# A change to a kernel

A Trainium2 kernel in raw Bass. Each change is traced through the code before it is run; then its result is given, and at the end why.

## The inputs

From the reference program:

~~~python
kernel_name = 'mk_decoder_preln_d2_seqx_r8_209ff1'
~~~

The reference program's inputs, by name, type and shape:

~~~text
x: float32 [64, 128, 128]
ctx_1024: float32 [64, 77, 128]
fside_BxSxS2_0: float32 [64, 128, 77]
mask_BxSxS2_ik1: int32 [64, 128, 77]
L0_attn_w_q: float32 [128, 128]
L0_attn_w_k: float32 [128, 128]
L0_attn_w_v: float32 [128, 128]
L0_attn_w_o: float32 [128, 128]
L0_xattn_wq_k: float32 [128, 128]
L0_xattn_wq_b: float32 [128]
L0_xattn_wk_k: float32 [128, 128]
L0_xattn_wk_b: float32 [128]
L0_xattn_wv_k: float32 [128, 128]
L0_xattn_wv_b: float32 [128]
L0_xattn_wo_k: float32 [128, 128]
L0_xattn_wo_b: float32 [128]
L0_ffn_gate_w: float32 [512, 128]
L0_ffn_up_w: float32 [512, 128]
L0_ffn_down_w: float32 [128, 512]
L0_ffn_s_in: float32 [1]
L0_ffn_s_in_down: float32 [1]
L1_attn_Wk: float32 [128, 128]
L1_attn_bk: float32 [128]
L1_attn_Wq: float32 [128, 128]
L1_attn_bq: float32 [128]
L1_attn_Wv: float32 [128, 128]
L1_attn_bv: float32 [128]
L1_attn_Wp: float32 [128, 128]
L1_attn_bp: float32 [128]
L1_xattn_qkv_w: float32 [384, 128]
L1_xattn_qkv_b: float32 [384]
L1_xattn_sa_out_w: float32 [128, 128]
L1_xattn_sa_out_b: float32 [128]
L1_xattn_in_proj_w: float32 [384, 128]
L1_xattn_in_proj_b: float32 [384]
L1_xattn_mha_out_w: float32 [128, 128]
L1_xattn_mha_out_b: float32 [128]
L1_xattn_lin1_w: float32 [512, 128]
L1_xattn_lin1_b: float32 [512]
L1_xattn_lin2_w: float32 [128, 512]
L1_xattn_lin2_b: float32 [128]
L1_xattn_ln1_g: float32 [128]
L1_xattn_ln1_b: float32 [128]
L1_xattn_ln2_g: float32 [128]
L1_xattn_ln2_b: float32 [128]
L1_xattn_ln3_g: float32 [128]
L1_xattn_ln3_b: float32 [128]
L1_ffn_router_w: float32 [128, 8]
L1_ffn_router_b: float32 [8]
L1_ffn_w_c_fc: float32 [8, 128, 512]
L1_ffn_b_c_fc: float32 [8, 1, 512]
L1_ffn_w_gate: float32 [8, 128, 512]
L1_ffn_b_gate: float32 [8, 1, 512]
L1_ffn_w_c_proj: float32 [8, 512, 128]
L1_ffn_b_c_proj: float32 [8, 1, 128]
~~~

## The kernel

This version passes the check below. Parts that the changes do not touch are left out, as marked.

~~~python
from contextlib import ExitStack, contextmanager
import numpy as np
import concourse.bass as bass
from concourse import mybir
ALU = mybir.AluOpType
ACT = mybir.ActivationFunctionType
F32 = mybir.dt.float32
BF16 = mybir.dt.bfloat16
F16 = mybir.dt.float16
I32 = mybir.dt.int32
U32 = mybir.dt.uint32
AX_X = mybir.AxisListType.X
N_EXPERT = 8
CAPACITY = 38
P = 128
# ... lines 16 to 45 left out
        before, self.nc.sbuf_base = self.nc.sbuf_base, address
# ... lines 47 to 52 left out
class Stage:
    def __init__(self, core, name, place, before):
        self.core, self.name, self.place, self.before = core, name, place, before
# ... lines 56 to 63 left out
    def begin(self, engine):
        for sem in self.from_one:
            engine.sem_inc(sem, 1)
        engine.sem_inc(self.core.opened, 1)
    def enter(self, engine):
        self.before.over(engine)
        engine.wait_ge(self.core.opened, self.place)
# ... lines 71 to 92 left out
    def link(self, engine, ins, n=1):
# ... lines 94 to 104 left out
        ins = dve.scalar_tensor_tensor(out=y, in0=t, scalar=1.5, in1=y, op0=ALU.add, op1=ALU.mult)
        link(ins) if step < 2 else chain.last(dve, ins)
class LayerNorm:
    def __init__(self, stage, prefix):
        core = self.core = stage.core
# ... lines 110 to 116 left out
    def statistics(self, dve, i, source):
# ... lines 118 to 136 left out
    def centre(self, dve, i, s, u, gain, done):
        dve.wait_ge(self.mv_done, i + UNIT * (s + 1))
        for b in range(QUAD):
            ins = dve.scalar_tensor_tensor(out=u[:, b, :], in0=u[:, b, :], scalar=self.mv[s][:, b, 0:1], in1=gain,
# ... lines 141 to 163 left out
def quad_cols(core, q, b=0, n=1):
# ... lines 165 to 191 left out
class QuadNorm:
    def __init__(self, stage, prefix):
        core = self.core = stage.core
# ... lines 195 to 201 left out
    def statistics(self, dve, q, source):
# ... lines 203 to 222 left out
def l0_attention(core, psum, before):
# ... lines 224 to 236 left out
    sem = sems(stage, "xn xnT_ps xnT qk_ps v_ps v_evac qk_evac sq ss qk_n hi lo parts kqT_ps kqT s_ps "
# ... lines 238 to 240 left out
    xnT = [core.sb(f"a0_xnT{s}", [P, QUAD * P]) for s in range(2)]
# ... lines 242 to 259 left out
    K_BANK = (ODD, EVEN, ODD, EVEN)
# ... lines 261 to 267 left out
    def vector(dve):
        def statistics(q):
# ... lines 270 to 273 left out
            ln.statistics(dve, q, lambda b: quad_cols(core, q, b))
        def normalise(q, c):
# ... lines 276 to 325 left out
        def run(after):
            stage.enter(dve)
            def segment(c, h, p, l):
                if l:
                    statistics(l)
                elif h:
                    stage.wait_x(dve, 2)
                    dve.wait_ge(core.opened, 2)
                    after["statistics"](0)
                elif c:
                    after["statistics"](1)
# ... lines 337 to 350 left out
                if l:
                    normalise(l, c)
# ... lines 353 to 367 left out
                elif not c and not h:
# ... lines 369 to 383 left out
            statistics(first)
            blank(dve, 0, sem["zeros"])
            normalise(first, None)
# ... lines 387 to 389 left out
        return dict(run=run)
    def gpsimd(pool):
# ... lines 392 to 405 left out
        def run(after):
            stage.enter(pool)
            def segment(c, h, p, l):
# ... lines 409 to 416 left out
                elif h:
                    pool.wait_ge(core.opened, 2)
                    after["roots"](0)
                elif c:
                    after["roots"](1)
# ... lines 422 to 429 left out
        return dict(run=run)
    def scalar(act):
# ... lines 432 to 442 left out
        def input_copy(q, c):
# ... lines 444 to 446 left out
            act.copy(xnT[q.s][:], psum[:, EVEN, :]).then_inc(sem["xnT"], UNIT)
        def queries_copy(q, k):
            act.wait_ge(sem["qk_ps"], q.at + UNIT // 2 * (k + 1))
            act.wait_ge(sem["qk_n"], q.at)
            act.copy(qk[:, 2 * k:2 * k + 2, :].rearrange("p b c -> p (b c)"),
                     psum[:, EVEN, :]).then_inc(sem["qk_evac"], UNIT // 2)
# ... lines 453 to 459 left out
        def run(after):
            stage.enter(act)
            def segment(c, h, p, l):
                if h:
                    queries_copy(h, 1)
# ... lines 465 to 471 left out
                if p and not c:
                    after["input"]()
                    after["normalise"](1, (0, 1))
# ... lines 475 to 483 left out
                elif h:
                    act.wait_ge(core.opened, 2)
                    after["normalise"](0, (0, 1))
                elif c:
# ... lines 488 to 495 left out
                if l:
                    queries_copy(l, 0)
                elif h:
                    after["normalise"](0, (2, 3))
                elif c:
# ... lines 501 to 507 left out
            queries_copy(first, 0)
            segments(act, N_QUADS, segment)
        return dict(run=run)
    def tensor(pe):
        def turn_input(q):
            pe.wait_ge(sem["xn"], q.at + UNIT)
            for b in range(QUAD):
                ins = pe.transpose(psum[:, EVEN, b * P:(b + 1) * P], xn[q.s][:, b, :], core.ident)
            ins.then_inc(sem["xnT_ps"], UNIT)
        def queries(q, k):
            if k == 0:
                pe.wait_ge(sem["xnT"], q.at + UNIT)
            else:
                pe.wait_ge(sem["qk_evac"], q.at + UNIT // 2)
            for b in (2 * k, 2 * k + 1):
                ins = pe.matmul(psum[:, EVEN, (b % 2) * 2 * C:(b % 2 + 1) * 2 * C], xnT[q.s][:, b * P:(b + 1) * P],
                                core.w["l0_qkT"][:], start=True, stop=True)
            ins.then_inc(sem["qk_ps"], UNIT // 2)
        def values_in(q):
            for b in range(QUAD):
                ins = pe.matmul(psum[:, ODD, b * C:(b + 1) * C], xnT[q.s][:, b * P:(b + 1) * P],
                                core.w["l0_qkvT"][:, 2 * C:3 * C], start=True, stop=True)
            ins.then_inc(sem["v_ps"], UNIT)
        def keys(q, n):
            pe.wait_ge(sem["parts"], q.at + UNIT)
            bank = psum[:, K_BANK[n], :].bitcast(F16)
            for w in range(2):
                for g in range(JH):
                    at = (n * JH + g) * P
                    ins = pe.transpose(bank[:, (w * JH + g) * P:(w * JH + g + 1) * P],
# ... lines 538 to 583 left out
        def run(after):
            stage.enter(pe)
            def segment(c, h, p, l):
# ... lines 587 to 608 left out
                if l:
# ... lines 610 to 613 left out
                    turn_input(l)
                elif c and not h:
                    pe.wait_ge(core.opened, 2)
# ... lines 617 to 627 left out
                if p:
                    if h:
                        pe.wait_ge(sem["v_evac"], h.at + UNIT)
                    elif c:
# ... lines 632 to 637 left out
                elif c and not h:
# ... lines 639 to 656 left out
                if h:
                    if l:
                        pe.wait_ge(sem["qk_evac"], l.at + UNIT)
                    elif c:
# ... lines 661 to 664 left out
                elif c:
                    after["input"]()
            first = Quad(1, 0)
            turn_input(first)
# ... lines 669 to 671 left out
        return dict(run=run)
# ... lines 673 to 722 left out
def prepare(core, psum, inp):
    nc = core.nc
    core.w, core.b = {}, {}
# ... lines 726 to 730 left out
    core.ident, core.turn, core.until = tables["ident"], tables["turn"], tables["until"]
    core.cos_k, core.sin_k, core.cos_q, core.sin_q = (tables[n] for n in ("cos_k", "sin_k", "cos_q", "sin_q"))
    core.slot, core.expert = tables["slot"], tables["expert"]
    core.head_mask = {8: tables["mask8"], 16: tables["mask16"]}
    core.minus_half = core.sb("minus_half", [P, QUAD * 32])
    core.ident16 = core.sb("ident16", [P, P], BF16)
    core.ident_half = core.sb("ident_half", [P, P], F16)
    core.ones16 = core.sb("ones16", [P, P], BF16)
    core.one = core.sb("one", [P, 1])
    core.until16 = core.sb("until16", [P, P], BF16)
    core.ones = core.sb("ones", [P, P])
    core.far = core.sb("far", [P, P // 2], F16)
    core.bo_rows = core.sb("bo_rows", [P, C], BF16)
    core.kbias_cols = core.sb("kbias_cols", [P, 4])
    core.kbias2_cols = core.sb("kbias2_cols", [P, 2])
    core.bvo_rows = core.sb("bvo_rows", [P, C], BF16)
    core.lin1_bias = core.sb("lin1_bias", [P, 4])
    n_blocks = len(TRANSPOSED)
    wT = core.sb("wT", [P, n_blocks * P])
    for name in dict.fromkeys(t[0] for t in TRANSPOSED):
        at = [k for k, t in enumerate(TRANSPOSED) if t[0] == name]
        core.w[name] = wT[:, at[0] * P:(at[-1] + 1) * P]
    for name in DIRECT:
        core.w[name] = core.sb(f"w_{name}", [P, C])
    core.w["router"] = core.sb("w_router", [P, N_EXPERT])
    for name in ("l1a_qJ", "l1a_kJ", "l1a_vp", "x_vo", "x_q"):
        core.w[name] = core.sb(f"w_{name}", [P, C])
# ... lines 758 to 760 left out
        core.b[name] = core.sb(f"b_{name}", [P, n])
    for name in ("l1a_bvp", "x_bvo", "x_plus2", "x_plus3"):
        core.b[name] = core.sb(f"b_{name}", [P, C])
    core.bias_col = core.sb("bias_col", [P, P])
    core.bias_at, at = {}, 0
    for name, _, n in BIAS_ROWS:
        core.bias_at[name] = at
        at += n
    n_rows = at
    core.rot_bias = core.sb("rot_bias", [P, 2])
    core.scaled_bias = core.sb("scaled_bias", [P, 2])
    core.wq16 = core.sb("wq16", [P, 12 * P], BF16)
    core.alpha = core.sb("alpha", [P, 3])
    core.free = nc.sbuf_base
# ... lines 775 to 798 left out
    for k, (_, src, r, c0) in enumerate(TRANSPOSED):
# ... lines 800 to 802 left out
        elif src == "L1_xattn_lin1_w":
# ... lines 804 to 812 left out
    w_loads.append((core.w["router"][:], inp["L1_ffn_router_w"]))
# ... lines 814 to 1012 left out
def l0_cross(core, psum, before, inp, late, early):
# ... lines 1014 to 1021 left out
    sem = sems(stage, "xn xnT_ps xnT q_ps qT ctxT_ps ctxT kT_ps kexp v_ps v neg s_ps max sub exp sum rden gated "
# ... lines 1023 to 1037 left out
    xn, xnT = sb("xn", [P, QUAD, C]), sb("xnT", [P, QUAD * P])
# ... lines 1039 to 1065 left out
    def tensor(pe):
        def turn_input(q):
            pe.wait_ge(sem["xn"], q.at + UNIT)
            pe.wait_ge(sem["kexp"], q.at + UNIT)
            for b in range(QUAD):
                ins = pe.transpose(psum[:, MISC, b * P:(b + 1) * P], xn[:, b, :], core.ident)
            ins.then_inc(sem["xnT_ps"], UNIT)
        def queries(q, p):
            pe.wait_ge(sem["xnT"], q.at + UNIT)
# ... lines 1075 to 1078 left out
            pe.matmul(psum[:, MISC, :], core.w["l0x_q"][:], xnT[:], start=True, stop=True).then_inc(sem["q_ps"], UNIT)
# ... lines 1080 to 1090 left out
        def values_in(q):
            pe.wait_ge(sem["xnT"], q.at + UNIT)
# ... lines 1093 to 1146 left out
        def run(after):
            def segment(c, h, p, l):
# ... lines 1149 to 1190 left out
                if l:
                    turn_input(l)
# ... lines 1193 to 1198 left out
            turn_input(second)
# ... lines 1200 to 1204 left out
        return dict(run=run, context=lead_context, keys=lambda: keys(first), input=lambda: turn_input(first),
                    values=lambda: values_in(first), queries=lambda: queries(first, None))
    def scalar(act):
# ... lines 1208 to 1221 left out
        def input_copy(q, c):
# ... lines 1223 to 1225 left out
            act.copy(xnT[:], psum[:, MISC, :]).then_inc(sem["xnT"], UNIT)
        def queries_copy(q, p):
            act.wait_ge(sem["q_ps"], q.at + UNIT)
            if p:
                act.wait_ge(sem["s_ps"], p.at + UNIT)
            act.activation(qT[q.s][:], psum[:, MISC, :], ACT.Identity, bias=core.scaled_bias[:, 0:1],
                           scale=float(DH) ** -0.5).then_inc(sem["qT"], UNIT)
        def normalise(q, two):
# ... lines 1234 to 1243 left out
        def turned(q, n, chunks, before):
            for j in chunks:
                act.wait_ge(sem["pT_ps"], q.at + UB * n + j + 1)
                if j % 2 == 0 and (n >= 2 or before):
                    act.wait_ge(sem["pv_ps"], q.at + UB * (n - 2) + j + 2)
                act.copy(pT[0:NCTX, n % 2, j, :], psum[0:NCTX, TURN + j % 2, :]).then_inc(sem["pT"], 1)
# ... lines 1250 to 1253 left out
        def run(after):
            def segment(c, h, p, l):
                if p:
                    turned(p, 2, (2, 3), True)
                if h:
                    keys_copy(h, (0, 1), p)
                if p:
                    turned(p, 3, (0, 1), True)
                if h:
                    keys_copy(h, (2, 3), p)
                if p:
                    turned(p, 3, (2, 3), True)
                if h:
                    input_copy(h, c)
                if l:
                    normalise(l, (0, 1))
# ... lines 1270 to 1273 left out
                if c:
                    turned(c, 0, (0, 1), p)
                    exp(c, 2)
                    turned(c, 0, (2, 3), p)
                if h:
                    queries_copy(h, p)
                if c:
                    turned(c, 1, (0, 1), p)
                    exp(c, 3)
                    turned(c, 1, (2, 3), p)
                if l:
                    context_copy(l, h)
                    normalise(l, (2, 3))
                if c:
                    turned(c, 2, (0, 1), p)
                if h:
                    exp(h, 0)
            queries_copy(first, None)
            context_copy(second, first)
            normalise(second, (2, 3))
# ... lines 1294 to 1296 left out
        return dict(run=run, normalise=lambda n, two: normalise(quads[n], two),
                    context=lambda: context_copy(first, None), keys=lambda two: keys_copy(first, two, None),
                    input=lambda: input_copy(first, None))
    def gpsimd(pool):
# ... lines 1301 to 1308 left out
        def weights(q, n):
            pool.wait_ge(sem["gated"], q.at + UB * (n + 1))
            pool.wait_ge(sem["rden"], q.at + UB * (n + 1))
            g = heads(gated[:, n % 2, :])
            pool.tensor_tensor(g, g, bc(rden[:, n % 2, :], 2, NCTX), ALU.mult).then_inc(sem["weighted"], UB)
        def roots(q, before):
            pool.wait_ge(sem["mean"], q.at + UNIT)
            pool.tensor_scalar(ve[q.s][:], mv[q.s][:, :, 1], LN_EPS, None, ALU.add).then_inc(sem["ve"], UNIT)
            pool.tensor_scalar(lower[q.s][:], mv[q.s][:, :, 0], -1.0, None, ALU.mult)
            if before:
                pool.wait_ge(sem["xn"], before.at + UNIT)
            pool.wait_ge(sem["ve"], q.at + UNIT)
            pool.tensor_tensor(rstd[q.s][:], ve[q.s][:], core.minus_half[:, 0:QUAD], ALU.pow).then_inc(sem["rstd"], UNIT)
            pool.wait_ge(sem["rstd"], q.at + UNIT)
            pool.tensor_tensor(shift[q.s][:], lower[q.s][:], rstd[q.s][:], ALU.mult).then_inc(sem["shift"], UNIT)
        def run(after):
            def segment(c, h, p, l):
                if p:
                    weights(p, 0)
                    for n in range(1, QUAD):
                        gates(p, n, True)
                        weights(p, n)
                if l:
                    roots(l, c)
# ... lines 1333 to 1339 left out
        return dict(run=run, roots=lambda n: roots(quads[n], None), blank=blank)
    def vector(dve):
        def statistics(q, c):
# ... lines 1343 to 1388 left out
        def run(after):
            def segment(c, h, p, l):
                if l:
                    statistics(l, c)
# ... lines 1393 to 1430 left out
        return dict(run=run, statistics=lambda n: statistics(quads[n], None), masks=lambda n: masks(quads[n], None),
# ... lines 1432 to 1435 left out
def l0_ffn(core, psum, before, inp):
    nc = core.nc
    FF = 512
# ... lines 1439 to 1470 left out
    GATE_BANK, UP_BANK, TURN_BANK, DOWN_BANK, SMALL_BANK, X_ABS_BANK, ABS_BANK = range(7)
# ... lines 1472 to 1478 left out
    turned = lambda k: psum[:, TURN_BANK, :].bitcast(BF16)[:, k * FF:(k + 1) * FF]
# ... lines 1480 to 1484 left out
    def tensor(pe):
        def turn_input(q):
            pe.wait_ge(sem["xq"], q.at + UNIT)
            for b in range(QUAD):
                ins = pe.transpose(turned(0)[:, b * P:(b + 1) * P], xq[:, b * C:(b + 1) * C], core.ident16[:])
            ins.then_inc(sem["xqT_ps"], UNIT)
# ... lines 1491 to 1498 left out
        def turn_hidden(q, b):
            pe.wait_ge(sem[f"hq{b // 2}"], q.at + UNIT)
            for k in range(NF):
                at = (b % 2) * FF + k * P
                ins = pe.transpose(turned(0)[:, k * P:(k + 1) * P], hq[:, b // 2, at:at + P], core.ident16[:])
# ... lines 1504 to 1510 left out
        def run(after):
            stage.enter(pe)
            def segment(p, c, h, l, m):
# ... lines 1514 to 1538 left out
                if m:
                    if c:
                        pe.wait_ge(sem["hqT"], c.at + UNIT)
                    elif l:
                        pe.wait_ge(sem["xqT"], l.at + UNIT)
                    turn_input(m)
# ... lines 1545 to 1562 left out
        return dict(run=run)
    def scalar(act):
        def normalise(q, k):
# ... lines 1566 to 1577 left out
        def input_copy(q):
# ... lines 1579 to 1581 left out
            act.copy(xqT[:], turned(0)).then_inc(sem["xqT"], UNIT)
# ... lines 1583 to 1590 left out
        def hidden_copy(q, b):
            act.wait_ge(sem[f"hqT_ps{b // 2}"], q.at + UNIT // 2 * (b % 2 + 1))
            act.wait_ge(sem[f"down_ps{(b + 2) % QUAD}"], q.at + (UNIT if b >= 2 else 0))
            act.copy(hqT[:, b % 2, :], turned(0)).then_inc(sem["hqT"], UB)
        def run(after):
            stage.enter(act)
            def segment(p, c, h, l, m):
                if p:
                    hidden_copy(p, 0)
# ... lines 1600 to 1603 left out
                if p:
                    hidden_copy(p, 1)
                if h:
                    gate_silu(h, 2)
                if m:
                    normalise(m, 0)
                if h:
                    gate_silu(h, 3)
                if m:
                    normalise(m, 1)
                if c:
                    hidden_grid(c, 1)
                if p:
                    hidden_copy(p, 2)
                    hidden_copy(p, 3)
# ... lines 1619 to 1624 left out
        return dict(run=run)
    def gpsimd(pool):
        def roots(q):
            pool.wait_ge(sem["mean"], q.at + UNIT)
            pool.tensor_scalar(ve[q.s][:], mv[q.s][:, :, 1], LN_EPS, None, ALU.add).then_inc(sem["ve"], UNIT)
            pool.tensor_scalar(lower[q.s][:], mv[q.s][:, :, 0], -1.0, None, ALU.mult)
            pool.wait_ge(sem["xn"], q.at)
            pool.wait_ge(sem["ve"], q.at + UNIT)
            pool.tensor_tensor(rstd[q.s][:], ve[q.s][:], core.minus_half[:, 0:QUAD], ALU.pow).then_inc(sem["rstd"], UNIT)
            pool.wait_ge(sem["rstd"], q.at + UNIT)
            pool.tensor_tensor(shift[q.s][:], lower[q.s][:], rstd[q.s][:], ALU.mult).then_inc(sem["shift"], UNIT)
# ... lines 1636 to 1661 left out
        def run(after):
            stage.enter(pool)
            def segment(p, c, h, l, m):
# ... lines 1665 to 1670 left out
                if m:
                    roots(m)
# ... lines 1673 to 1685 left out
        return dict(run=run)
    def vector(dve):
        def statistics(q):
# ... lines 1689 to 1765 left out
        def run(after):
            stage.enter(dve)
            def segment(p, c, h, l, m):
                if p:
                    hidden_round(p, 1)
                if m:
                    statistics(m)
# ... lines 1773 to 1803 left out
        return dict(run=run)
# ... lines 1805 to 1807 left out
def l1_attention(core, psum, before):
# ... lines 1809 to 1811 left out
    sem = sems(stage, "stats mean ve rstd shift xn_lo xn_hi xnT_ps xnT z0_ps z1_ps z2_ps z3_ps z0 z1 z2 z3 sin_k sin_q "
# ... lines 1813 to 1818 left out
    xn, xnT = sb("xn", [P, QUAD, C]), pair("xnT", [P, QUAD * P])
# ... lines 1820 to 1829 left out
    def tensor(pe):
        def turn_input(q):
            pe.wait_ge(sem["xn_lo"], q.at + UNIT)
            pe.wait_ge(sem["xn_hi"], q.at + UNIT)
            pe.wait_ge(sem["xnT"], q.at)
            for b in range(QUAD):
                ins = pe.transpose(psum[:, IN_BANK, b * P:(b + 1) * P], xn[:, b, :], core.ident)
            ins.then_inc(sem["xnT_ps"], UNIT)
        def project(q, j):
            if j == 0:
                pe.wait_ge(sem["xnT"], q.at + UNIT)
            pe.wait_ge(sem[f"z{j}"], q.at)
            pe.matmul(psum[:, Z_BANK + j, :], core.w[WEIGHTS[j]][:], xnT[q.s][:], start=True,
                      stop=True).then_inc(sem[f"z{j}_ps"], UNIT)
        def values_in(q):
            pe.wait_ge(sem["vp"], q.at)
            for b in range(QUAD):
                ins = pe.matmul(psum[:, VALUE_BANK, b * C:(b + 1) * C], xnT[q.s][:, b * P:(b + 1) * P],
# ... lines 1848 to 1865 left out
        def run(after):
            stage.enter(pe)
            def segment(p, c, h, l, m):
# ... lines 1869 to 1871 left out
                if l:
                    turn_input(l)
# ... lines 1874 to 1882 left out
        return dict(run=run)
    def scalar(act):
        def turned(q, j, dst, ready, used):
            act.wait_ge(sem[ready], q.at + UNIT)
            act.wait_ge(sem[used], q.at)
            act.activation(dst[:], z_bank(j), ACT.Identity, bias=BIASES[j]).then_inc(sem[f"z{j}"], UNIT)
        def input_copy(q, c):
# ... lines 1890 to 1892 left out
            act.copy(xnT[q.s][:], psum[:, IN_BANK, :]).then_inc(sem["xnT"], UNIT)
# ... lines 1894 to 1909 left out
        def run(after):
            stage.enter(act)
            def segment(p, c, h, l, m):
                if p:
                    softplus(p)
                if h:
                    turned(h, 1, k_turned, "z1_ps", "rot_k")
                if l:
                    input_copy(l, c)
                if h:
                    turned(h, 3, q_turned, "z3_ps", "rot_q")
# ... lines 1921 to 1925 left out
        return dict(run=run)
    def gpsimd(pool):
        def roots(q):
            pool.wait_ge(sem["mean"], q.at + UNIT)
            pool.tensor_scalar(ve[q.s][:], mv[q.s][:, :, 1], LN_EPS, None, ALU.add).then_inc(sem["ve"], UNIT)
            pool.tensor_scalar(lower[q.s][:], mv[q.s][:, :, 0], -1.0, None, ALU.mult)
            pool.wait_ge(sem["xn_lo"], q.at)
            pool.wait_ge(sem["xn_hi"], q.at)
            pool.wait_ge(sem["ve"], q.at + UNIT)
            pool.tensor_tensor(rstd[q.s][:], ve[q.s][:], core.minus_half[:, 0:QUAD], ALU.pow).then_inc(sem["rstd"], UNIT)
            pool.wait_ge(sem["rstd"], q.at + UNIT)
            pool.tensor_tensor(shift[q.s][:], lower[q.s][:], rstd[q.s][:], ALU.mult).then_inc(sem["shift"], UNIT)
# ... lines 1938 to 1949 left out
        def run(after):
            stage.enter(pool)
            def segment(p, c, h, l, m):
                if c:
                    add_bias(c)
                if m:
                    roots(m)
# ... lines 1957 to 1962 left out
        return dict(run=run)
    def vector(dve):
        def statistics(q, h):
# ... lines 1966 to 1999 left out
        def weights(q):
            dve.wait_ge(sem["ln"], q.at + UNIT)
            dve.wait_ge(sem["o_ps"], q.at)
            dve.scalar_tensor_tensor(out=wt[:].rearrange("p b t -> p (b t)"), in0=psum[:, W_BANK, :], scalar=0.0,
                                     in1=ab[:], op0=ALU.max, op1=ALU.add).then_inc(sem["w"], UNIT)
# ... lines 2005 to 2009 left out
        def run(after):
            stage.enter(dve)
            def segment(p, c, h, l, m):
                if m:
                    statistics(m, h)
# ... lines 2015 to 2022 left out
                if p:
                    weights(p)
# ... lines 2025 to 2032 left out
        return dict(run=run)
# ... lines 2034 to 2036 left out
def l1_cross(core, psum, before, inp):
# ... lines 2038 to 2085 left out
    def tensor(pe):
        def turn(q, bank, src, ready, done):
            pe.wait_ge(ready, q.at + UNIT)
            for b in range(QUAD):
                ins = pe.transpose(psum[:, bank, b * P:(b + 1) * P], src[:, b, :], core.ident)
# ... lines 2091 to 2106 left out
        def turn_input(q):
            turn(q, INPUT_BANK, z[0], sem["z0"], sem["tT_ps"])
# ... lines 2109 to 2171 left out
        def run(after):
            stage.enter(pe)
            def segment(c, h, p, l):
                if h:
                    if p:
                        pe.wait_ge(sem["u2"], p.at + UNIT)
                    elif c:
# ... lines 2179 to 2182 left out
                        pe.wait_ge(sem["u3"], p.at)
                        pe.wait_ge(sem["pT"], p.at + UNIT)
                    else:
                        pe.wait_ge(sem["ctxT"], h.at + UNIT)
                    turn_context(l)
                if p:
                    if h:
# ... lines 2190 to 2200 stand in the diff
                    pe.wait_ge(sem["tT"], h.at + UNIT)
                    values_in(h)
                if p:
                    if c:
                        pe.wait_ge(sem["sub"], c.at + UNIT)
                    else:
                        pe.wait_ge(sem["hT"], p.at)
# ... lines 2208 to 2223 left out
                    turn_weights(c, 0, 2)
                    pe.wait_ge(sem["pT"], c.at + 4)
                    turn_weights(c, 0, 3)
                if p:
                    hidden(p, 2)
                    hidden(p, 3)
                if h:
# ... lines 2231 to 2237 stand in the diff
                if c:
                    if h:
                        pe.wait_ge(sem["v"], h.at + UNIT)
                    else:
                        pe.wait_ge(sem["yT"], p.at + UNIT)
                    values(c, 0, 0)
                    values(c, 0, 1)
                    values(c, 0, 2)
                    values(c, 0, 3)
                    pe.wait_ge(sem["pT"], c.at + 6)
                    turn_weights(c, 1, 0)
                    pe.wait_ge(sem["pT"], c.at + 8)
                    turn_weights(c, 1, 1)
                if h:
# ... lines 2252 to 2258 stand in the diff
                    pe.wait_ge(sem["pT"], c.at + 12)
                    turn_weights(c, 1, 3)
                if h:
                    if p:
                        pe.wait_ge(sem["hT"], p.at + UNIT)
                    elif c:
# ... lines 2265 to 2273 left out
                        pe.wait_ge(sem["pT"], c.at + 14)
                    else:
                        pe.wait_ge(sem["kexp"], h.at + UNIT)
                    keys(l)
                if c:
                    if h:
# ... lines 2280 to 2286 stand in the diff
                if h:
                    pe.wait_ge(sem["sub"], h.at + 8)
                    scores(h, 1)
                if p:
                    if c:
                        pe.wait_ge(sem["pT"], c.at + UNIT)
# ... lines 2293 to 2297 left out
                if l:
# ... lines 2299 to 2302 left out
                    turn_input(l)
# ... lines 2304 to 2312 left out
            turn_input(first)
            segments(pe, N_QUADS, segment)
        return dict(run=run)
    def scalar(act):
        def evacuate(q, dst, bank, ready, used, done):
            act.wait_ge(ready, q.at + UNIT)
            act.wait_ge(used, q.at)
            act.copy(dst[:], psum[:, bank, :]).then_inc(done, UNIT)
# ... lines 2321 to 2334 left out
        def first_copy(q):
            evacuate(q, zT[1], FIRST_BANK, sem["z1T_ps"], sem["q_ps"], sem["z1T"])
        def queries_copy(q, before):
            act.wait_ge(sem["q_ps"], q.at + UNIT)
            if before:
                act.wait_ge(sem["s_ps"], before.at + UNIT)
            act.activation(qT[q.s][:], psum[:, QUERY_BANK, :], ACT.Identity, bias=core.scaled_bias[:, 1:2],
                           scale=float(DH) ** -0.5).then_inc(sem["qT"], UNIT)
        def normalise(q, k, half, source):
# ... lines 2344 to 2352 left out
        def normalise_input(q, half):
            normalise(q, 0, half, lambda b: quad_cols(core, q, b))
        def normalise_first(q, half):
            normalise(q, 1, half, lambda b: psum[:, SELF_BANK, b * C:(b + 1) * C])
        def normalise_second(q, half):
            normalise(q, 2, half, lambda b: u2[:, b, :])
# ... lines 2359 to 2361 left out
        def turned(q, n, c):
            act.wait_ge(sem["pT_ps"], q.at + UU * n + UC * (c + 1))
            act.wait_ge(sem["pv_ps"], q.at)
            act.copy(pT[0:NCTX, n, c, :], psum[0:NCTX, TURN_BANKS[c % 2], :]).then_inc(sem["pT"], UC)
# ... lines 2366 to 2369 left out
        def hidden_copy(q, k):
            act.wait_ge(sem["l1_ps"], q.at + UNIT // NF * (k + 1))
            act.wait_ge(sem["u3_ps"], q.at)
            act.activation(hT[:, k, :], psum[:, S_BANK + k, :], ACT.Relu,
                           bias=lin1_b[:, k:k + 1]).then_inc(sem["hT"], UNIT // NF)
        def run(after):
            stage.enter(act)
            def segment(c, h, p, l):
                if p:
                    turned(p, 1, 3)
# ... lines 2380 to 2388 left out
                    input_copy(h)
                if p:
                    normalise_second(p, 0)
                    normalise_second(p, 1)
                    second_copy(p)
                if c:
# ... lines 2395 to 2433 stand in the diff
            context_copy(first)
            segments(act, N_QUADS, segment)
        return dict(run=run)
    def gpsimd(pool):
        def roots(q, k):
            pool.wait_ge(sem[f"mean{k}"], q.at + UNIT)
            pool.tensor_scalar(ve[k][q.s][:], mv[k][q.s][:, :, 1], LN_EPS, None, ALU.add).then_inc(sem[f"ve{k}"], UNIT)
            if k < 3:
                pool.tensor_scalar(lower[k][q.s][:], mv[k][q.s][:, :, 0], -1.0, None, ALU.mult)
            pool.wait_ge(sem[f"z{k}"], q.at)
            pool.wait_ge(sem[f"ve{k}"], q.at + UNIT)
            pool.tensor_tensor(rstd[k][q.s][:], ve[k][q.s][:], core.minus_half[:, 0:QUAD],
                               ALU.pow).then_inc(sem[f"rstd{k}"], UNIT)
            if k < 3:
                pool.wait_ge(sem[f"rstd{k}"], q.at + UNIT)
                pool.tensor_tensor(shift[k][q.s][:], lower[k][q.s][:], rstd[k][q.s][:], ALU.mult).then_inc(sem[f"shift{k}"], UNIT)
# ... lines 2450 to 2462 left out
        def weights(q, n):
            pool.wait_ge(sem["rden"], q.at + UU * (n + 1))
            s = heads(score[:, n, :])
            pool.tensor_tensor(s, s, bc(rden[:, n, :], 2, NCTX), ALU.mult).then_inc(sem["weighted"], UU)
        def gain(q):
            pool.wait_ge(sem["z3"], q.at + UNIT)
            pool.wait_ge(sem["x_out"], q.at)
            pool.tensor_tensor(w3[:], z[3][:], bc(core.b["ln3_g"][:], 1, QUAD), ALU.mult).then_inc(sem["gained"], UNIT)
# ... lines 2471 to 2474 left out
        def run(after):
            stage.enter(pool)
            def segment(c, h, p, l):
                if l:
                    roots(l, 0)
                if h:
                    first_residual(h, p)
                if c:
                    roots(c, 2)
                    add_bias(c)
                if h:
# ... lines 2486 to 2501 stand in the diff
            roots(first, 0)
            roots(first, 1)
            pool.memset(v[1][:], 0.0).then_inc(sem["blank"], 1)
            segments(pool, N_QUADS, segment)
        return dict(run=run)
    def vector(dve):
        def statistics(q, k, source):
# ... lines 2509 to 2516 left out
        def input_statistics(q):
            statistics(q, 0, lambda b: quad_cols(core, q, b))
        def first_statistics(q):
            dve.wait_ge(sem["u1_ps"], q.at + UNIT)
            statistics(q, 1, lambda b: psum[:, SELF_BANK, b * C:(b + 1) * C])
# ... lines 2522 to 2526 left out
        def second_statistics(q):
            dve.wait_ge(sem["u2"], q.at + UNIT)
            statistics(q, 2, lambda b: u2[:, b, :])
# ... lines 2530 to 2533 left out
        def third_statistics(q):
            dve.wait_ge(sem["u3"], q.at + UNIT)
            statistics(q, 3, lambda b: u3[:, b, :])
# ... lines 2537 to 2574 left out
        def run(after):
            stage.enter(dve)
            def segment(c, h, p, l):
# ... lines 2578 to 2587 left out
                if c and not h:
                    after["keys"]()
                    after["slots"](0)
                    after["slots"](1)
                elif not c and not h:
                    after["slots"](4)
                if h:
                    denominators(h, 0)
                    maximum(h, 1)
                    reciprocals(h, 0)
                if p:
                    third_sum(p)
                if h:
# ... lines 2601 to 2610 stand in the diff
                    denominators(h, 1)
# ... lines 2612 to 2633 stand in the diff
            input_statistics(first)
            first_statistics(first)
            values_copy(first, None)
            dve.wait_ge(sem["blank"], 2)
            segments(dve, N_QUADS, segment)
            dve.wait_ge(sem["x_out"], 1 + UNIT * N_QUADS)
        return dict(run=run)
# ... lines 2641 to 2643 left out
def moe(core, psum, before, inp, out, early, late):
    nc = core.nc
    E, K, F = N_EXPERT, CAPACITY, 512
    NF = F // P
    SLOTS = E * K
# ... lines 2649 to 2651 left out
    N = PER_ITER
    stage = Stage(core, "m", 6, before)
    sem = sems(stage, "xn xnT_ps xnT logit_ps logit top idx oh diff eexp prob count_ps used pos key "
# ... lines 2655 to 2660 left out
    xnT = core.sb("m_xnT", [P, N * P])
    logit = core.sb("m_logit", [P, N, E])
# ... lines 2663 to 2665 left out
    oh = core.sb("m_oh", [P, 2, N, E], BF16)
    prod = core.sb("m_prod", [P, 2, N, E])
# ... lines 2668 to 2675 left out
    xt = core.sb("m_xt", [P, E, N, K])
# ... lines 2677 to 2684 left out
    oT = o_all[:, 0:N * SLOTS].rearrange("p (b e s) -> p b e s", b=N, e=E)
# ... lines 2686 to 2689 left out
    STEPS = E * NF
# ... lines 2691 to 2696 left out
        sp.wait_ge(sem["stored"], 16 * (core.n_batch // PER_ITER))
    def tensor(pe):
        def turn_input(i, s):
            if s == 1:
                pe.wait_ge(sem["xnT"], i + UNIT)
            for b in range(QUAD):
                n = s * QUAD + b
# ... lines 2704 to 2713 stand in the diff
            pe.wait_ge(sem["oh"], i + STEP)
            pe.wait_ge(sem["logit"], i + STEP)
            flat = [oh[:, k, :, :].rearrange("p b e -> p (b e)") for k in range(2)]
            pe.matmul(psum[:, bank, 0:N * E], core.until16[:], flat[0], start=True, stop=True)
            pe.matmul(psum[:, bank, N * E:2 * N * E], core.ones16[:], flat[0], start=True, stop=False)
            pe.matmul(psum[:, bank, N * E:2 * N * E], core.until16[:], flat[1], start=False,
                      stop=True).then_inc(sem["count_ps"], STEP)
        def dispatch(i, n, bank=2):
            pe.wait_ge(sem["disp"], i + BATCH * (n + 1))
            pe.wait_ge(sem["h"] if n < 2 else sem["xt"], i + (0 if n < 2 else BATCH * (n - 1)))
            pe.matmul(psum[:, bank + n % 2, 0:SLOTS], xn[:, n, :], disp[:, n % 2, :], start=True,
                      stop=True).then_inc(sem["xt_ps"], BATCH)
        def iteration(i, ahead):
# ... lines 2727 to 2754 left out
            for k in range(STEPS + LAG):
# ... lines 2756 to 2761 left out
                if ahead and k in (9, 13):
                    pe.wait_ge(sem["x_out"], i)
                    turn_input(i + STEP, (k - 9) // NF)
                if ahead and k == 17:
                    router(i + STEP)
                if ahead and k == 26:
                    places(i + STEP)
# ... lines 2769 to 2799 left out
            with pe.Fori(1, core.loop_end - STEP, STEP) as i:
                iteration(i, True)
            iteration(core.loop_end - 1, False)
        def lead_dispatch(n):
            if n == 0:
                pe.wait_ge(sem["used"], 1 + STEP)
# ... lines 2806 to 2812 stand in the diff
            act.wait_ge(sem["xnT_ps"], i + UNIT * (s + 1))
            act.copy(xnT[:, s * QUAD * P:(s + 1) * QUAD * P], psum[:, 1, :]).then_inc(sem["xnT"], UNIT)
        def chosen_exp(i):
            act.wait_ge(sem["diff"], i + STEP)
            act.activation(ex[:], diff[:], ACT.Exp).then_inc(sem["eexp"], STEP)
        def slots_copy(i, n, bank=2):
            act.wait_ge(sem["xt_ps"], i + BATCH * (n + 1))
            act.copy(xt[:, :, n, :], psum[:, bank + n % 2, 0:SLOTS].rearrange("p (e s) -> p e s", e=E)
                     ).then_inc(sem["xt"], BATCH)
        def iteration(i, ahead):
# ... lines 2823 to 2852 left out
            expert_out(E - 1)
# ... lines 2854 to 2876 left out
        return dict(run=run, input=lambda s: input_copy(1, s), slots=lambda n: slots_copy(1, n, 0))
    def gpsimd(pool):
# ... lines 2879 to 2883 left out
                for s in range(STREAMS):
                    ln.rsqrt(pool, i, s)
        return dict(run=run, roots=lambda s: ln.rsqrt(pool, 1, s))
    def vector(dve):
        link = lambda ins: chain.link(dve, ins)
        def statistics(i, s):
# ... lines 2890 to 2899 stand in the diff
            for n in range(N):
                ins = dve.max(top[:, n, :], logit[:, n, :])
            ins.then_inc(sem["top"], STEP)
            dve.wait_ge(sem["top"], i + STEP)
            dve.tensor_tensor(diff[:], top[:, :, 1], top[:, :, 0], ALU.subtract).then_inc(sem["diff"], STEP)
        def choose(i):
            for n in range(N):
                ins = dve.max_index(idx[:, n, :], top[:, n, :], logit[:, n, :])
# ... lines 2908 to 2910 left out
            for k in range(2):
                ins = dve.tensor_tensor(oh[:, k, :, :], bc(idxf[:, k, :], 2, E), bc(core.expert, 1, N), ALU.is_equal)
# ... lines 2913 to 2919 left out
        def finish(i, bank=1):
            dve.wait_ge(sem["count_ps"], i + STEP)
            dve.wait_ge(sem["oh"], i + STEP)
            dve.tensor_tensor(prod[:].rearrange("p k b e -> p (k b e)"), psum[:, bank, 0:2 * N * E],
# ... lines 2924 to 2928 left out
        def keys(i):
            link(dve.tensor_scalar(over[:], pos[:], float(K), -4.0 * P * E, ALU.is_ge, ALU.mult))
# ... lines 2931 to 2934 left out
        def slots(i, n):
# ... lines 2936 to 2942 left out
        def iteration(i, ahead):
# ... lines 2944 to 2953 left out
            for k in range(STEPS):
# ... lines 2955 to 2967 left out
                if ahead and k in (2, 3):
                    statistics(i + STEP, k - 2)
                if ahead and k in (5, 6):
                    normalise(i + STEP, k - 5)
                if ahead and k == 21:
                    best(i + STEP)
# ... lines 2974 to 2979 left out
            for s in range(STREAMS):
                if ahead:
                    for n in ((0, 1, 2, 3, 4, 5), (6, 7))[s]:
                        slots(i + STEP, n)
                dve.wait_ge(sem["y_ps"], i + UNIT * (s + 1))
                x = core.x_cols(i, s, 0, QUAD)
                dve.tensor_tensor(x, x, psum[:, 1, :], ALU.add).then_inc(sem["x_out"], UNIT)
        def run(after):
            stage.enter(dve)
            with dve.Fori(1, core.loop_end - STEP, STEP) as i:
# ... lines 2990 to 2996 stand in the diff
            keys(1)
        return dict(run=run, statistics=lambda s: statistics(1, s), normalise=lambda s: normalise(1, s),
                    choose=lead_choose, keys=lead_keys, slots=lambda n: slots(1, n))
    stage.sync, stage.tensor, stage.scalar, stage.gpsimd, stage.vector = sync, tensor, scalar, gpsimd, vector
    return stage
def decoder(nc, inp, out, n_batch, const_place):
    with ExitStack() as ctx:
        core = Core(nc, ctx, n_batch)
        core.const_place = const_place
        psum = ctx.enter_context(nc.psum_tensor("psum", [P, 8, 512], F32))
        core.x = core.sb("x_resident", [P, n_batch * C])
        core.x_first = nc.alloc_semaphore("x_first")
        core.x_in = nc.alloc_semaphore("x_in")
        core.experts_in = nc.alloc_semaphore("experts_in")
        core.entered = nc.alloc_semaphore("entered")
        core.opened = nc.alloc_semaphore("opened")
# ... lines 3013 to 3018 left out
        core.w_fc = core.sb("w_fc", [P, N_EXPERT, 4 * P])
        core.w_gate = core.sb("w_gate", [P, N_EXPERT, 4 * P])
        core.w_proj = core.sb("w_proj", [P, N_EXPERT, 4, C])
# ... lines 3022 to 3083 left out
~~~

## The check

Each version is built for the chip and then run in the instruction-level simulator with its race detector on. The run must end, and the outputs must be finite and agree with the reference within bounds. A version can fail by a data race, a semaphore race, a deadlock, NaN or inf, wrong values, a read of memory that it has not written, or a refusal by the build. The simulator fills memory that was never written with NaN and refuses most reads of bytes that still belong to an earlier tile.

## Change 1, to the kernel above

~~~diff
--- before.py
+++ after.py
@@ -2190,11 +2190,9 @@
                         pe.wait_ge(sem["kexp"], h.at + UNIT)
                     else:
                         pe.wait_ge(sem["pT"], p.at + 14)
+                        after["logits_read"]()
                     turn_second(p)
-                if c and not h:
-                    pe.wait_ge(core.opened, 6)
-                    after["input"](0)
-                elif p and not c:
+                if p and not c:
                     after["dispatch"](0)
                     after["dispatch"](1)
                 if h:
@@ -2231,7 +2229,8 @@
                     pe.wait_ge(sem["z1"], h.at + UNIT)
                     turn_first(h)
                 elif c:
-                    after["input"](1)
+                    pe.wait_ge(core.opened, 6)
+                    after["input"](0)
                 else:
                     after["dispatch"](2)
                     after["dispatch"](3)
@@ -2252,7 +2251,7 @@
                     pe.wait_ge(sem["z1T"], h.at + UNIT)
                     queries(h)
                 elif c:
-                    after["router"]()
+                    after["input"](1)
                 if c:
                     pe.wait_ge(sem["pT"], c.at + 10)
                     turn_weights(c, 1, 2)
@@ -2280,7 +2279,7 @@
                         pe.wait_ge(sem["qT"], h.at + UNIT)
                     else:
                         pe.wait_ge(sem["u2"], p.at + UNIT)
-                        after["logits_read"]()
+                        after["router"]()
                     project(c)
                     if not h:
                         after["places"]()
@@ -2395,39 +2394,39 @@
                     exp(c, 1)
                 if l:
                     context_copy(l)
-                elif c and not h:
+                elif not c and not h:
+                    after["slots"](0)
+                    after["slots"](1)
+                if p:
+                    hidden_copy(p, 0)
+                if c:
+                    turned(c, 0, 0)
+                    turned(c, 0, 1)
+                if h:
+                    normalise_first(h, 0)
+                if c:
+                    turned(c, 0, 2)
+                if h:
+                    normalise_first(h, 1)
+                if p:
+                    hidden_copy(p, 1)
+                if c:
+                    turned(c, 0, 3)
+                if h:
+                    first_copy(h)
+                if p:
+                    hidden_copy(p, 2)
+                    hidden_copy(p, 3)
+                if c and not h:
                     act.wait_ge(core.opened, 6)
                     after["input"](0)
-                elif not c:
-                    after["slots"](0)
-                    after["slots"](1)
-                if p:
-                    hidden_copy(p, 0)
-                if c:
-                    turned(c, 0, 0)
-                    turned(c, 0, 1)
-                if h:
-                    normalise_first(h, 0)
-                if c:
-                    turned(c, 0, 2)
-                if h:
-                    normalise_first(h, 1)
-                if p:
-                    hidden_copy(p, 1)
-                if c:
-                    turned(c, 0, 3)
-                if h:
-                    first_copy(h)
+                if c:
+                    turned(c, 1, 0)
+                    turned(c, 1, 1)
+                if h:
+                    queries_copy(h, p)
                 elif c:
                     after["input"](1)
-                if p:
-                    hidden_copy(p, 2)
-                    hidden_copy(p, 3)
-                if c:
-                    turned(c, 1, 0)
-                    turned(c, 1, 1)
-                if h:
-                    queries_copy(h, p)
                 if c:
                     turned(c, 1, 2)
             first = Quad(1, 0)
@@ -2486,16 +2485,16 @@
                     weights(h, 0)
                 if l:
                     roots(l, 1)
-                elif h:
+                if p:
+                    roots(p, 3)
+                if h:
+                    weights(h, 1)
+                if p:
+                    gain(p)
+                if p and h and not l:
                     pool.wait_ge(core.opened, 6)
                     after["roots"](0)
                     after["roots"](1)
-                if p:
-                    roots(p, 3)
-                if h:
-                    weights(h, 1)
-                if p:
-                    gain(p)
                 if c:
                     second_residual(c)
             first = Quad(1, 0)
@@ -2601,10 +2600,6 @@
                     subtract(h, 1, c)
                 if l:
                     first_statistics(l)
-                elif h:
-                    dve.wait_ge(core.opened, 6)
-                    after["statistics"](0)
-                    after["statistics"](1)
                 if p:
                     third_statistics(p)
                 if h:
@@ -2612,22 +2607,26 @@
                     reciprocals(h, 1)
                 if l:
                     values_copy(l, c)
-                elif h:
-                    after["normalise"](0)
-                    after["normalise"](1)
-                elif c:
+                elif c and not h:
                     after["slots"](2)
-                else:
+                elif not c:
                     after["slots"](5)
                     after["slots"](6)
                 if p:
                     normalise_third(p, 0)
                     normalise_third(p, 1)
-                    if c and not h:
+                    if h and not l:
+                        dve.wait_ge(core.opened, 6)
+                        after["statistics"](0)
+                        after["statistics"](1)
+                    elif c and not h:
                         after["slots"](3)
                     elif not c:
                         after["slots"](7)
                     residual(p)
+                    if h and not l:
+                        after["normalise"](0)
+                        after["normalise"](1)
             dve.memset(v[0][:], 0.0).then_inc(sem["blank"], 1)
             dve.wait_ge(sem["blank"], 1)
             first = Quad(1, 0)
@@ -2704,10 +2703,10 @@
                 pe.wait_ge(sem["xn"], i + BATCH * (n + 1))
                 ins = pe.transpose(psum[:, 1, b * P:(b + 1) * P], xn[:, n, :], core.ident)
             ins.then_inc(sem["xnT_ps"], UNIT)
-        def router(i):
+        def router(i, bank=1):
             pe.wait_ge(sem["xnT"], i + STEP)
             for n in range(N):
-                ins = pe.matmul(psum[:, 1, n * E:(n + 1) * E], xnT[:, n * P:(n + 1) * P], core.w["router"][:],
+                ins = pe.matmul(psum[:, bank, n * E:(n + 1) * E], xnT[:, n * P:(n + 1) * P], core.w["router"][:],
                                 start=True, stop=True)
             ins.then_inc(sem["logit_ps"], STEP)
         def places(i, bank=1):
@@ -2806,7 +2805,7 @@
             if n == 1:
                 before.last(pe, "u2")
             dispatch(1, n, 0)
-        return dict(run=run, input=lambda s: turn_input(1, s), router=lambda: router(1), places=lambda: places(1, 0),
+        return dict(run=run, input=lambda s: turn_input(1, s), router=lambda: router(1, 2), places=lambda: places(1, 0),
                     logits_read=lambda: pe.wait_ge(sem["logit"], 1 + STEP), dispatch=lead_dispatch)
     def scalar(act):
         def input_copy(i, s):
@@ -2890,10 +2889,10 @@
             ln.statistics_of(dve, i, s, lambda b: core.x_cols(i, s, b))
         def normalise(i, s):
             ln.apply(dve, i, s, lambda b: core.x_cols(i, s, b), lambda b: xn[:, s * QUAD + b, :], sem["xn"])
-        def best(i):
+        def best(i, bank=1):
             chain.start(i)
             dve.wait_ge(sem["logit_ps"], i + STEP)
-            dve.tensor_tensor(logit[:], psum[:, 1, 0:N * E].rearrange("p (b e) -> p b e", b=N),
+            dve.tensor_tensor(logit[:], psum[:, bank, 0:N * E].rearrange("p (b e) -> p b e", b=N),
                               bc(core.b["router_b"][:], 1, N), ALU.add).then_inc(sem["logit"], STEP)
             dve.wait_ge(sem["logit"], i + STEP)
             dve.memset(ln.spare[:], 0.0)
@@ -2990,7 +2989,7 @@
                 iteration(i, True)
             iteration(core.loop_end - 1, False)
         def lead_choose():
-            best(1)
+            best(1, 2)
             choose(1)
         def lead_keys():
             finish(1, 0)
~~~

### Trace

1. The diff, hunk by hunk.
- PE, first: `after["logits_read"]()` enters the `else` before `turn_second(p)`. The `c and not h` block with `core.opened` 6 and `input(0)` goes.
- PE, second: `input(1)` gives way to the `opened` wait and `input(0)`.
- PE, third: `router` gives way to `input(1)`.
- PE, fourth: `logits_read` before `project(c)` gives way to `router`.
- ACT: the copies `input(0)` and `input(1)` move later. `slots(0)`, `slots(1)` are reached under `elif not c and not h`.
- Pool: the lead `roots(0)`, `roots(1)` and their `opened` wait move behind `gain(p)`.
- DVE: lead `statistics` move behind `normalise_third(p, 1)`, lead `normalise` behind `residual(p)`. Three branch heads around `slots` are rewritten.
- moe PE: `router(i, bank=1)`; the lead calls `router(1, 2)`.
- moe DVE: `best(i, bank=1)` reads that bank; the lead calls `best(1, 2)`.

2. The tail trips must be named first. The pipeline moves a quad from l to h to c to p, as the copy chain shows: `turned(c, 1, 2)` ends an ACT trip and `turned(p, 1, 3)` opens the next one. With last quad N the tail is: trip A (h=N, c=N-1, p=N-2, l none), trip B (c=N, p=N-1, h none), trip C (p=N only). That trip B carries a p is confirmed by PE code under `if c:` with no h, `pe.wait_ge(sem["yT"], p.at + UNIT)`, and by DVE code under `if p:` that tests `c and not h`.

3. DVE and Pool in trip A: does the later lead work make a cycle? DVE runs `normalise_third(p, 0)`, `normalise_third(p, 1)`, `statistics(0)`, `statistics(1)`, `residual(p)`, then `normalise`. Pool runs `roots(p, 3)`, `weights(h, 1)`, `gain(p)`, then the lead roots. `gain` waits for `z3`, which normalise_third precedes. The lead roots follow statistics that DVE issues without needing the roots. `normalise` needs the roots, which need only `gain` and the statistics. `residual(p)` plainly uses the gained product, and `gain` is ahead of the roots on Pool. No cycle appears in the printed order. The bodies of `residual` and `ln.rsqrt` are left out.

4. The new conditions on Pool and DVE: `p and h and not l` and, inside `if p:`, `h and not l`. Both are true in trip A alone, provided a p exists there. They pair one to one, so each runs once. The `opened` wait to 6 stands before the first lead statement on each of the two engines.

5. ACT in trip B: now `hidden_copy(p, 2)`, `hidden_copy(p, 3)`, the `opened` wait, `input(0)`, `turned(c, 1, 0)`, `turned(c, 1, 1)`, `input(1)`, `turned(c, 1, 2)`. PE in trip B: `hidden(p, 2)`, `hidden(p, 3)`, `input(0)`, `values(c, 0, ...)`, `turn_weights(c, 1, 0)`, `turn_weights(c, 1, 1)`, `input(1)`, `turn_weights(c, 1, 2)`. The copy order matches the production order. `turn_input(1, 1)` waits `sem["xnT"]` at 1 + UNIT, which `input_copy` for s=0 increments by UNIT earlier on ACT. This closes.

6. The bank argument: `router(1, 2)` writes columns 0 to 63 of bank 2 (8 batches times 8 experts, fp32), and `best(1, 2)` reads `psum[:, 2, 0:64]`. Writer and reader agree, and the steady calls keep bank 1 by the default. fp32 PSUM into a DVE add with an SBUF second operand is legal. Who else uses bank 2 in l1_cross is set in left-out lines.

7. Now `logits_read`. It is `pe.wait_ge(sem["logit"], 1 + STEP)`. Which increment meets it? The only printed increment is in `best`: `bc(core.b["router_b"][:], 1, N), ALU.add).then_inc(sem["logit"], STEP)`. For the lead, `best(1, 2)` first executes `dve.wait_ge(sem["logit_ps"], i + STEP)`, that is 1 + STEP. The only increment of `logit_ps` shown is `ins.then_inc(sem["logit_ps"], STEP)` in `router`. So PE may pass `logits_read` only after PE itself has issued `router(1, 2)`. The opening `from_one` increment is 1, STEP short.

8. Does the PE order satisfy this? The first PE hunk now reads, under `if p:`:
`if h: pe.wait_ge(sem["kexp"], h.at + UNIT)`
`else: pe.wait_ge(sem["pT"], p.at + 14)` then `after["logits_read"]()`, then `turn_second(p)`.
The `else` tests only h. Trip A has h, so it skips the wait. Trip C has p and no h, so it takes it, after the router has run. Trip B has p=N-1 and h none, so it takes it too.

9. In trip B the router is called in the fourth hunk: under `if c:`, in the `else` of `if h:`, `pe.wait_ge(sem["u2"], p.at + UNIT)` then `after["router"]()`, then `project(c)`. That point lies after `turn_second(p)`, `values` and `turn_weights(c, 1, 3)` of trip B. Could the router have been issued in an earlier trip? The old call stood under `elif c` of a later `if h:` and is deleted; the other use of the name is the new one, and trips with h take the `qT` branch. Could another printed line raise `logit`? `iteration` calls `best(i + STEP)`, but in the moe run, which comes after l1_cross on DVE.

10. So PE reaches trip B, meets `logits_read` with `logit` at most 1 and a target of 1 + STEP. DVE's `best(1, 2)` waits on `logit_ps`, which PE would raise only further down its own instruction stream. A PE wait blocks the later PE instructions of its queue; the Trainium skill says TensorE matmuls start in program order and pulls only LDWEIGHTS ahead, so the router matmul cannot overtake it. In the old order router preceded `logits_read` inside trip B, so the cycle is new. ACT then stalls on `hidden_copy(p, 0)` or a neighbour, and Pool and DVE stall behind.

11. Weighing: the wait cycle is certain on every schedule at trip B. Any bank 2 sharing in l1_cross would matter only after the router runs, which never happens. The moved statistics, roots and copies close on the printed lines. The forecast is a hang, with PE at `sem["logit"]` before `turn_second` in the last trip but one.

Verdict before the run: it deadlocks (chance of passing: 4 in 100).

### Result

The version deadlocked.

~~~text
DeadlockException: Deadlock detected!
simulate(): machine quiescent with 5 timeline(s) still parked — deadlock:
  Core 0: DVE waits for ACT, ACT waits for PE, PE waits for DVE.
  The program has branches, so an instruction said to be still to come may never run.
  Core 0: DVE is stuck at I-8391 (EventSemaphore, just before kernel.py:2565): x1_exp (Sem164) is 249 and must be >= 257. ACT I-11307 (Activation, kernel.py:2360) would add 8, but comes 3 instructions after I-11304, where ACT is stuck.
  Core 0: ACT is stuck at I-11304 (EventSemaphore, just before kernel.py:2319): x1_z2T_ps (Sem174) is 225 and must be >= 241. PE I-4789 (Matmult, kernel.py:2090) would add 16, but comes 4 instructions after I-4785, where PE is stuck; 1 more instruction would add to it.
  Core 0: PE is stuck at I-4785 (EventSemaphore, just before kernel.py:2090): m_logit (Sem104) is 1 and must be >= 33. DVE I-8436 (TensorTensor, kernel.py:2895) would add 32, but comes 40 instructions after I-8391, where DVE is stuck; 1 more instruction would add to it.
  Core 0: PL is stuck at I-13174 (EventSemaphore, just before kernel.py:2465): x1_rden (Sem166) is 249 and must be >= 257. DVE I-8394 (Reciprocal, kernel.py:2568) would add 8, but comes 3 instructions after I-8391, where DVE is stuck.
  Core 0: SP is stuck at I-13676 (ISA, kernel.py:80): entered (Sem227) is 20 and must be >= 24. PL I-13226 (EventSemaphore, just before kernel.py:2880) would add 1, but comes 41 instructions after I-13174, where PL is stuck; 3 more instructions would add to it.
~~~

## Trying a fix

Steps 8 to 10 found this fault: the PE line's `m_logit`, 1 against 33, is `logits_read` before trip B's `turn_second(p)`, and DVE's add of 32 is `best(1, 2)`. The wait needs `not c`, leaving it to trip C, behind the router.

~~~diff
--- before.py
+++ after.py
@@ -2191,5 +2191,6 @@
                     else:
                         pe.wait_ge(sem["pT"], p.at + 14)
-                        after["logits_read"]()
+                        if not c:
+                            after["logits_read"]()
                     turn_second(p)
                 if p and not c:
~~~

Trip B now reaches `router`, so `best(1, 2)` can run; trip C waits after it. Between them only `project(c)` precedes `places`, which itself waits for `logit`. The `u2` waits before `project(c)` and lead dispatch 1 suggest that project writes bank 1, clear of bank 2. The risks are an unprinted bank 2 user before the router and a second cycle among the moved lead calls. Neither shows on the printed lines, so a pass is likelier. Chance of passing: 77 in 100.

The patched version passed the check.

The run confirms that trip B gets past `turn_second(p)` and that the check meets no fault behind it; the patched version was not run on a chip. The patch cures the fault and gives up nothing of the change. In trip C the kept wait is already met, since `places(1, 0)` waited for the same count of `logit` in trip B. Before `project(c)`, behind the router, should also do (not run), but project would then wait for the logits.

## Why change 1 failed

An instruction behind an unmet wait on its own engine does not run, so a wait must not stand before the instruction that its increment depends on. The rule comes from the code and the message. Before the change PE issued the router ahead of `turn_weights(c, 1, 2)` and met `logits_read` only later, before `project(c)`. A chip would hang by the same waits (not run).

The trace in hindsight. The forecast was right. Steps 7 to 9 decided it: the `else` tests only h, so the wait falls due in trip B, before the router of that same trip.

Step 10 closes the cycle through `logit_ps` and the router. The message stops earlier, with DVE parked on `x1_exp` 40 instructions before the logit add. The first cycle stands in the printed code. The second is taken from the message, since the DVE lines around `x1_exp` are left out. Step 10's ACT stall, "`hidden_copy(p, 0)` or a neighbour", was a guess and came too late in the trip: the message shows ACT waiting for `x1_z2T_ps` in `evacuate`, ahead of the exp that DVE needs and so ahead of `hidden_copy(p, 0)`.

Step 3 rested on the left-out bodies of `residual` and `ln.rsqrt`, and step 6 left bank 2 open. The patched version keeps both arrangements, so the check met no fault there.

To carry over. When a wait moves earlier in a software-pipelined segment, or the work that it waits for moves later, list every trip whose branch reaches the wait. Check for each that no instruction on which the awaited increment depends, directly or through other engines, stands behind the wait on its own engine.
